# A change to a kernel

A Trainium2 kernel in raw Bass. Each change is traced through the code before it is run; then its result is given, and at the end why.

## The inputs

From the reference program:

~~~python
kernel_name = 'mk_gnn_preln_d2_gnn_r64_59b6d0'
~~~

The reference program's inputs, by name, type and shape:

~~~text
x: float32 [100000, 64]
src: int32 [50000]
dst: int32 [50000]
edge_attr_32: float32 [50000, 32]
L0_gnn_u: float32 [16, 1]
L0_gnn_W1: float32 [97, 128]
L0_gnn_b1: float32 [128]
L0_gnn_W2: float32 [128, 64]
L0_gnn_b2: float32 [64]
L1_gnn_W: float32 [64, 64]
L1_gnn_b: float32 [64]
~~~

## The kernel

This version passes the check below. Parts that the changes do not touch are left out, as marked.

~~~python
from contextlib import ExitStack
import concourse.bass as bass
from concourse import mybir
F32 = mybir.dt.float32
I32 = mybir.dt.int32
U32 = mybir.dt.uint32
BF16 = mybir.dt.bfloat16
F16 = mybir.dt.float16
ALU = mybir.AluOpType
ACT = mybir.ActivationFunctionType
AX = mybir.AxisListType
P = 128
N = 100000
E = 50000
FE = 32
D = 64
HID = 128
EPS = 1e-5
COLS = 512
POS = P * COLS
BT = 4
BLK = BT * P
BLOCKS = -(-E // BLK)
PAIRS = BLOCKS // 2
STEP = 1024
UNIT = 128
PER = 8
WP = 112
CONST = (125, 122)
AHEAD = 2
REC = 98
KEY = 96
GROUPS = 800
SPAN = 12
LAST = BLOCKS * PER
PAD = GROUPS * UNIT
DUMMY = STEP
ROWS = BLOCKS * STEP + DUMMY
HALF_E = E // 2
LOW = 15
SPLIT = 507 * P
LOW_TOP = SPLIT + 255
HIGH_ADD = 2 ** 16 + 256 - SPLIT
BIG = 3.4028e38
XRING = 8
HRING = 2
RRING = 4
WRING = 4
ORING = 3
SRC_REC, SRC_WIN, SRC_HOT, SRC_EXP, SRC_ADD, SRC_PUT = 2, 5, 7, 8, 9, 11
DST_TAKE, DST_CONV, DST_UP, DST_REC, DST_WIN, DST_HOT, DST_EXP, DST_ADD, DST_PUT = 2, 3, 4, 5, 9, 11, 12, 13, 15
# ... lines 52 to 54 left out
def valid(n):
    return 0 <= n < BLOCKS
def build(nc, x, src, dst, edge_attr, u, W1, b1, W2, b2, W, b, out):
    T = nc.dram_tensor("node_table", [ROWS, D], F32).ap()
    rows_src = nc.dram_tensor("rows_src", [3, POS], F32).ap()
    rows_dst = nc.dram_tensor("rows_dst", [1, POS], F32).ap()
    recs = [nc.dram_tensor(f"records{s}", [(BLOCKS + 1) * BLK, REC], F32).ap() for s in range(2)]
    with ExitStack() as ctx:
        def sb(name, shape, dt=F32):
            return ctx.enter_context(nc.sbuf_tensor(name, shape, dt))
        def ps(name, shape):
            return ctx.enter_context(nc.psum_tensor(name, shape, F32))
        def sem(name):
            return ctx.enter_context(nc.semaphore(name))
        def several(name, k):
            return [sem(f"{name}_{b_}") for b_ in range(k)]
        def two(name):
            return several(name, 2)
# ... lines 73 to 104 left out
        wd = sb("wd", [P, 2, D])
# ... lines 106 to 156 left out
        wrong = sb("wrong", [P, 6])
        wrong1 = sb("wrong1", [P, 1])
        fast = sb("fast", [1, 1], I32)
        xa = [sb(f"xa{b_}", [P, BT, D]) for b_ in range(XRING)]
        source_i = sb("source_i", [P, BT], I32)
        stage_i = sb("stage_i", [P, BT], I32)
        c_rows = [sb(f"c_rows{b_}", [96, 2 * BLK]) for b_ in range(2)]
        feats = [sb(f"feats{b_}", [96, BLK]) for b_ in range(2)]
        carry = sb("carry", [96, 1])
        hid = [sb(f"hid{b_}", [P, BLK]) for b_ in range(2)]
        rec = [sb(f"rec{b_}", [P, BT, REC]) for b_ in range(RRING)]
        win = [sb(f"win{b_}", [P, 8, REC]) for b_ in range(WRING)]
        rest = [sb(f"rest{b_}", [P, BT, D]) for b_ in range(2)]
        rel = [sb(f"rel{b_}", [P, 8, 2], BF16) for b_ in range(2)]
        oneh = [[sb(f"oneh{s}_{b_}", [P, *shape, UNIT], BF16) for b_ in range(HRING)] for s, shape in enumerate(((PER // 2, 3), (PER,)))]
        din = [sb(f"din{b_}", [P, 2, BLK]) for b_ in range(2)]
        dout = [sb(f"dout{b_}", [P, 2, BLK]) for b_ in range(ORING)]
        stat = [sb(f"stat{b_}", [P, BT, 6]) for b_ in range(2)]
        mv = [sb(f"mv{b_}", [P, BT, 2]) for b_ in range(2)]
        sd = [sb(f"sd{b_}", [P, BT]) for b_ in range(2)]
        rstd = [sb(f"rstd{b_}", [P, BT]) for b_ in range(2)]
        nmr = [sb(f"nmr{b_}", [P, BT]) for b_ in range(2)]
        hn = [sb(f"hn{b_}", [P, BT, D]) for b_ in range(2)]
        agg = [sb(f"agg{b_}", [P, 2 * P]) for b_ in range(2)]
        whole = sb("whole", [P, BT, D])
        part = sb("part", [P, BT, D])
        gagg = sb("gagg", [D + 1, BLK])
        p_g = [ps(f"p_g{b_}", [P, BLK]) for b_ in range(2)]
        p_z = [ps(f"p_z{b_}", [P, BLK]) for b_ in range(2)]
        p_m = [ps(f"p_m{b_}", [P, BLK]) for b_ in range(2)]
        p_t = ps("p_t", [P, COLS])
        p_u = ps("p_u", [P, COLS])
        p_e = [[p_t, p_u], [p_t, p_u, p_z[1]]]
        p_d = [p_m, [p_m[0], p_m[1], p_z[0]]]
        p_s = [(p_t, p_u), p_m]
        s_w = sem("weights_loaded")
        s_const = sem("constants_made")
        s_pool = sem("pool_step")
        s_v = sem("vector_step")
        s_src = sem("src_loaded")
        s_pad = sem("pads_set")
        s_dpad = sem("dst_pads_set")
        s_dstl = sem("dst_loaded")
        s_dplane = sem("dst_planes")
        s_dturn = sem("dst_turned")
        s_dcols = sem("dst_columns")
        s_bound = sem("bounds_made")
        s_signs = sem("signs_summed")
        s_above = sem("above_made")
        s_near = sem("dst_starts_read")
        s_rows1 = sem("dst_starts_checked")
        s_base = sem("starts_summed")
        s_wrong = sem("wrong_counted")
        s_wsum = sem("wrong_summed")
        s_fast = sem("choice_made")
        table_ok = sem("table_ok")
        s_tail = sem("tail_filled")
        s_tt = two("to_turn")
        s_pt = two("pe_turned")
        s_pw = sem("pe_weights")
        s_flip = sem("flips_counted")
        s_keys = sem("keys_made")
        s_gi = sem("gather_indices_ready")
        s_col = sem("sorted_columns_copied")
        s_row = sem("rows_ready")
        s_rw = sem("rows_written")
        s_wts = sem("weights_ready")
        pool_blocks = sem("pool_blocks")
        pe_blocks = sem("pe_blocks")
        sp_steps = sem("sp_steps")
        s_r0 = sem("r0_ready")
        s_preset = sem("windows_preset")
        s_start = sem("src_starts_ready")
        gathered = several("gathered", XRING)
        rows_in = two("rows_in")
        scaled, turned, scanned, feats_ok = sem("scaled"), sem("turned"), sem("scanned"), sem("feats_ok")
        z_ok, hid_ok, m_ok = sem("z_ok"), sem("hid_ok"), sem("m_ok")
        upper_ok, rest_ok, middle_ok, lower_ok = sem("upper_ok"), sem("rest_ok"), sem("middle_ok"), sem("lower_ok")
        rec_out = several("rec_out", RRING)
        win_in = several("win_in", WRING)
        rel_ok, hot_ok, expanded, added = sem("rel_ok"), sem("hot_ok"), sem("expanded"), sem("added")
        d_in = [two(f"dense_in{s}") for s in range(2)]
        d_out = [several(f"dense_out{s}", ORING) for s in range(2)]
        stat_ok, var_ok, sd_ok, rstd_ok = sem("stat_ok"), sem("var_ok"), sem("sd_ok"), sem("rstd_ok")
        norm_ok, h_ok, ht_ok, hts_ok = sem("norm_ok"), sem("h_ok"), sem("ht_ok"), sem("hts_ok")
        g_dense_in, g_dense_ok, g_dense_out = two("g_dense_in"), two("g_dense_ok"), two("g_dense_out")
        g_row_in, g_row_ok, g_sent = two("g_row_in"), two("g_row_ok"), two("g_sent")
        g_pad, g_dst_in, g_rows_stored = sem("g_pad"), sem("g_dst_in"), sem("g_rows_stored")
        g_edge, g_source, g_x = sem("g_edge"), sem("g_source"), sem("g_x")
        g_stat, g_var, g_sd, g_rstd = sem("g_stat"), sem("g_var"), sem("g_sd"), sem("g_rstd")
        g_part = sem("g_part")
        g_norm, g_h, g_ht, g_c = sem("g_norm"), sem("g_h"), sem("g_ht"), sem("g_c")
        g_agg, g_carry, g_y, g_rec, g_stored = sem("g_agg"), sem("g_carry"), sem("g_y"), sem("g_rec"), sem("g_stored")
        turn_from, moves = [], 9 * 10 // 2
        for k in range(10, 17):
            turn_from.append(moves % 2)
            moves += 1 + (k - 9)
            turn_from.append(moves % 2)
            moves += 9
        key_tiles = [kb, ka]
        sorted_in, spare = key_tiles[moves % 2], key_tiles[1 - moves % 2]
        block = ctx.enter_context(nc.Block())
        def as_row(c):
            return c.rearrange("(a n) -> a n", a=1)
        def as_rows(c):
            return c.rearrange("(p j) -> p j", j=COLS)
        def words(tile):
            return tile[:, :, :].rearrange("p s w -> p (s w)").bitcast(BF16).rearrange("p (s w) -> p s w", w=2 * REC)
        def win_count(k):
            return sum(16 * PER // (2 if j < BLOCKS else 1) for j in range(k % WRING, k + 1, WRING))
        def delta(k):
            side, n = divmod(k, BLOCKS)
            return p_d[side][n % len(p_d[side])][:, 0:BT * D].rearrange("p (t d) -> p t d", d=D)
        high_half = [t[:, :, :].rearrange("p t d -> p (t d)").bitcast(BF16).rearrange("p (t d w) -> p t d w", t=BT, w=2)[:, :, :, 1] for t in rest]
        rec_words, win_words = [words(t) for t in rec], [words(t) for t in win]
        def rows_of(table, side, k):
            at = table[STEP * 2 * k:STEP * (2 * k + 2), :]
            if side == 0:
                return at.rearrange("(b p t) d -> p b (t d)", b=2, p=P)
            return at.rearrange("(s p) d -> p s d", p=P)
        def looped_rows(table, m):
            return table[bass.ds(STEP * m, STEP), :].rearrange("(q p t) d -> p q (t d)", p=P, t=2)
        def buf_rows(tile, b_=0):
            return tile[:, b_, :].rearrange("p (q r) -> p q r", q=4)
        def pair_rows(tile, side):
            if side == 0:
                return tile[:, :, :]
            return tile[:, :, :].rearrange("p b (s d) -> p (b s) d", d=D)
        left = N - (BLOCKS - 1) * STEP - 512
        def rec_rows(side, n, width=REC):
            return recs[side][BLK * n:BLK * (n + 1), :].rearrange("(p t) r -> p (t r)", t=BT)
        @block.sync
        def _(sp):
# ... lines 290 to 296 left out
            for to, of in ((0, 0), (1, 2), (2, 1)):
                sp.dma_start(w1_s[FE * to:FE * (to + 1), :], W1[FE * of:FE * (of + 1), :]).then_inc(s_w, 16)
            sp.dma_start(w1u[:, :], W1[96, :].rearrange("(p a) -> p a", a=1)).then_inc(s_w, 16)
            sp.dma_start(b1_s[:, :], b1.rearrange("(p a) -> p a", a=1)).then_inc(s_w, 16)
# ... lines 301 to 315 left out
            for s in range(2):
                sp.dma_start(recs[s][BLOCKS * BLK:, :].rearrange("(p t) r -> p (t r)", t=BT), pad_rec[:, 0:BT * REC]).then_inc(s_tail, 16)
            for t in (T, out):
                sp.dma_start(t[BLOCKS * STEP:ROWS, :].rearrange("(p c) d -> p (c d)", p=P), pad_rec[:, :]).then_inc(s_tail, 16)
            def store_row(r, tile, nth):
                sp.wait_ge(s_row, nth)
                sp.dma_start(as_rows(rows_src[r]), tile[:, :]).then_inc(s_rw, 16)
# ... lines 323 to 326 left out
            def windows(side, m):
# ... lines 328 to 334 left out
                if g >= WRING:
                    sp.wait_ge(expanded, g - WRING + 1)
                for q in range(PER // 2):
                    if side == 0:
                        sp.dma_start(win[g % WRING][0:WP, 2 * q:2 * q + 2, :],
                                     recs[side][bass.ds(at[2 * q], 2 * WP), :].rearrange("(a p) r -> p a r", a=2)).then_inc(win_in[g % WRING], 16)
                    else:
                        sp.dma_start(win[g % WRING][0:WP, q, :], recs[side][bass.ds(at[q], WP), :]).then_inc(win_in[g % WRING], 16)
            def load_dense(side, k, table):
                if k >= 2 or side == 1:
                    sp.wait_ge(added, BLOCKS * side + max(2 * k - 2, 0))
                if side == 0 and k == PAIRS - 1:
                    sp.dma_start(din[k % 2][:, 0, :], x[STEP * 2 * k:STEP * (2 * k + 1), :].rearrange("(p t) d -> p (t d)", p=P)).then_inc(d_in[side][k % 2], 16)
                    sp.dma_start(din[k % 2][0:(N - STEP * (2 * k + 1)) // 8, 1, :], x[STEP * (2 * k + 1):N, :].rearrange("(p t) d -> p (t d)", t=8)).then_inc(d_in[side][k % 2], 16)
                else:
                    sp.dma_start(pair_rows(din[k % 2], side), rows_of(table, side, k)).then_inc(d_in[side][k % 2], 16)
            def store_dense(side, k, table):
                sp.wait_ge(added, BLOCKS * side + 2 * k + 2)
                sp.dma_start(rows_of(table, side, k), pair_rows(dout[k % ORING], side)).then_inc(d_out[side][k % ORING], 16)
            for k in range(2):
                for r in range(3):
                    sp.dma_start(c_rows[k][FE * r:FE * (r + 1), :],
                                 rows_src[r, 2 * BLK * k:2 * BLK * (k + 1)].partition_broadcast(FE)).then_inc(rows_in[k], 16)
            for n in range(BLOCKS + SRC_PUT + 2):
                if n == SRC_WIN:
                    sp.wait_ge(s_preset, WRING)
                    sp.wait_ge(s_tail, 64)
                    sp.wait_ge(s_start, 1)
# ... lines 363 to 368 left out
            for b_ in range(ORING):
                sp.wait_ge(d_out[0][b_], 16 * ((PAIRS - 1 - b_) // ORING + 1))
            sp.sem_inc(table_ok, 1)
            sp.wait_ge(s_fast, 1)
            with sp.If(sp.value_load(fast[0:1, 0:1], min_val=0, max_val=1)):
# ... lines 374 to 380 left out
                for b_ in range(ORING):
                    sp.wait_ge(d_out[1][b_], 16 * ((PAIRS - 1 - b_) // ORING + 1))
            with sp.Else():
                def dense(side, table, to):
                    def step(n):
                        if table is x and isinstance(n, int):
                            sp.dma_start(buf_rows(din[0])[:, 0:2],
                                         x[N - left - 512:N - left, :].rearrange("(q p t) d -> p q (t d)", q=2, t=2)).then_inc(g_dense_in[side], 16)
                            sp.dma_start(buf_rows(din[0])[0:left // 2, 2], x[N - left:N, :].rearrange("(p t) d -> p (t d)", t=2)).then_inc(g_dense_in[side], 16)
                        else:
                            sp.dma_start(buf_rows(din[0]), looped_rows(table, n)).then_inc(g_dense_in[side], 16)
                        sp.wait_ge(g_dense_ok[side], n + 1)
                        sp.dma_start(looped_rows(to, n), buf_rows(dout[0])).then_inc(g_dense_out[side], 16)
                        sp.wait_ge(g_dense_out[side], 16 * (n + 1))
                        sp.sem_inc(sp_steps, 1)
# ... lines 396 to 398 left out
                def load_records(side):
                    with nc.sync.Fori(0, BLOCKS) as n:
                        if side == 0:
                            sp.dma_start(rec[0][:, :, :].rearrange("p t r -> p (t r)"),
                                         recs[side][bass.ds(BLK * n, BLK), :].rearrange("(p t) r -> p (t r)", t=BT)).then_inc(g_row_in[side], 16)
                        else:
                            sp.dma_start(rec[0][:, :, 0:D], recs[side][bass.ds(BLK * n, BLK), 0:D].rearrange("(p t) d -> p t d", t=BT)).then_inc(g_row_in[side], 16)
                        sp.wait_ge(g_sent[side], 16 * BT * (n + 1))
                        sp.sem_inc(sp_steps, 1)
# ... lines 408 to 422 left out
                with nc.sync.Fori(0, BLOCKS) as n:
                    sp.dma_start(c_rows[0][0:D, 0:BLK], rows_dst[0, bass.ds(BLK * n, BLK)].partition_broadcast(D)).then_inc(g_c, 16)
                    sp.wait_ge(g_rec, n + 1)
                    sp.dma_start(recs[1][bass.ds(BLK * n, BLK), 0:D].rearrange("(p t) d -> p t d", t=BT), whole[:, :, :]).then_inc(g_stored, 16)
                    sp.wait_ge(g_stored, 16 * (n + 1))
                    sp.sem_inc(sp_steps, 1)
                load_records(1)
        @block.gpsimd
        def _(pool):
            g = nc.gpsimd
            step = [0]
            def link(ins):
                step[0] += 1
                ins.then_inc(s_pool, 1)
                pool.wait_ge(s_pool, step[0])
# ... lines 438 to 502 left out
            def gather_attr(n):
                if n >= XRING:
                    pool.wait_ge(turned, n - XRING + 1)
                for t in range(BT):
                    g.indirect_dma_start(
                        out=xa[n % XRING][:, t, 0:FE], out_offset=None, in_=edge_attr,
                        in_offset=bass.IndirectOffsetOnAxis(ap=gi[0][:, BT * n + t:BT * n + t + 1], axis=0)).then_inc(gathered[n % XRING], 16)
            def gather_x(n):
                k = BLOCKS + n
                if n < XRING:
                    pool.wait_ge(turned, k - XRING + 1)
                else:
                    pool.wait_ge(h_ok, n - XRING + 1)
                for t in range(BT):
                    g.indirect_dma_start(
                        out=xa[k % XRING][:, t, :], out_offset=None, in_=T,
                        in_offset=bass.IndirectOffsetOnAxis(ap=gi[1][:, BT * n + t:BT * n + t + 1], axis=0)).then_inc(gathered[k % XRING], 16)
# ... lines 520 to 529 left out
                def scatter(side, table):
                    with g.Fori(0, BLOCKS) as n:
                        pool.wait_ge(g_row_ok[side], n + 1)
                        pool.sem_inc(pool_blocks, 1)
                        for t in range(BT):
                            g.indirect_dma_start(
                                out=table, out_offset=bass.IndirectOffsetOnAxis(ap=stage_i[:, t:t + 1], axis=0),
                                in_=whole[:, t, :], in_offset=None, compute_op=ALU.add).then_inc(g_sent[side], 16)
                    pool.wait_ge(g_sent[side], 16 * BT * BLOCKS)
# ... lines 539 to 556 left out
            def count_below(plane):
                for k in range(SPAN):
                    last = s.activation(sign_out[:, :], plane[:, :], ACT.Sign, bias=bound[:, k:k + 1], scale=-1.0,
                                        accum_out=signs[:, k:k + 1])
                    last.then_inc(s_signs, 1)
                    signs_n[0] += 1
                    if k < SPAN - 1:
                        act.wait_ge(s_signs, signs_n[0])
# ... lines 565 to 577 left out
            def scale_attr(n):
                act.wait_ge(gathered[n % XRING], 16 * BT * (n // XRING + 1))
                for t in range(BT):
                    last = s.activation(xa[n % XRING][:, t, FE:2 * FE], xa[n % XRING][:, t, 0:FE], ACT.Copy,
                                        scale=share[:, BT * n + t:BT * n + t + 1])
                last.then_inc(scaled, 1)
            def upper_windows(m):
                g = BLOCKS + m
                starts = start_row[1][0:1, PER * m + PER // 2:PER * (m + 1)]
                _, at = nc.values_load_multi_w_load_instructions(starts, engines=[mybir.EngineType.Activation], min_val=0, max_val=E,
                                                                 skip_runtime_bounds_check_because="each start is a count of rows, lowered to its limit on the chip")
                for n in range(AHEAD + 1) if m == 0 else [min(m + AHEAD, BLOCKS - 1)]:
                    stored = BLOCKS + n
                    act.wait_ge(rec_out[stored % RRING], 16 * (stored // RRING + 1))
                act.wait_ge(expanded, g - WRING + 1)
                for q in range(PER // 2):
                    s.dma_start(win[g % WRING][0:WP, PER // 2 + q, :], recs[1][bass.ds(at[q], WP), :]).then_inc(win_in[g % WRING], 16)
            def load_rows(k):
                act.wait_ge(feats_ok, 2 * k - 2)
                for r in range(3):
                    s.dma_start(c_rows[k % 2][FE * r:FE * (r + 1), :],
                                rows_src[r, 2 * BLK * k:2 * BLK * (k + 1)].partition_broadcast(FE)).then_inc(rows_in[k % 2], 16)
            def hidden(n):
                act.wait_ge(z_ok, n + 1)
                if n >= 2:
                    act.wait_ge(m_ok, n - 1)
                s.activation(hid[n % 2][:, :].rearrange("p (t n) -> p n t", n=P), p_z[n % 2][:, :].rearrange("p (n t) -> p n t", t=BT),
                             ACT.Relu, bias=bias_z[:, :]).then_inc(hid_ok, 1)
            def upper(k):
                act.wait_ge(m_ok, k + 1)
                if k >= RRING:
                    act.wait_ge(rec_out[k % RRING], 16 * (k // RRING))
                s.copy(rec_words[k % RRING][:, :, 0:D], delta(k)).then_inc(upper_ok, 1)
            def middle(side, n):
                k = BLOCKS * side + n
                act.wait_ge(rest_ok, k + 1)
                s.copy(rec[k % RRING][:, :, KEY], rn[side][:, BT * n:BT * (n + 1)])
                s.copy(rec_words[k % RRING][:, :, D:2 * D], high_half[k % 2]).then_inc(middle_ok, 1)
            def store_rec(side, n):
                k = BLOCKS * side + n
                act.wait_ge(middle_ok, k + 1)
                act.wait_ge(lower_ok, k + 1)
                s.dma_start(rec_rows(side, n), rec[k % RRING][:, :, :].rearrange("p t r -> p (t r)")).then_inc(rec_out[k % RRING], 16)
            def from_columns(to, of):
                return s.copy(to[:, :].rearrange("c (n t) -> c t n", t=BT), of[:, :].rearrange("c (t n) -> c t n", n=P))
# ... lines 623 to 648 left out
            def deviation(n):
                act.wait_ge(var_ok, n + 1)
                s.activation(sd[n % 2][:, :], mv[n % 2][:, :, 1], ACT.Sqrt, bias=eps_t[:, :]).then_inc(sd_ok, 1)
            def normalize(n):
                k = BLOCKS + n
                act.wait_ge(norm_ok, n + 1)
                if n >= 2:
                    act.wait_ge(ht_ok, n - 1)
                for t in range(BT):
                    last = s.activation(hn[n % 2][:, t, :], xa[k % XRING][:, t, :], ACT.Relu,
                                        bias=nmr[n % 2][:, t:t + 1], scale=rstd[n % 2][:, t:t + 1])
                last.then_inc(h_ok, 1)
            def take_turned(n):
                act.wait_ge(ht_ok, n + 1)
                if n >= 2:
                    act.wait_ge(m_ok, BLOCKS + n - 1)
                s.copy(agg[n % 2][:, :], p_g[n % 2][:, 0:2 * P]).then_inc(hts_ok, 1)
# ... lines 666 to 692 left out
        def _(dve):
            step = [0]
            v = nc.vector
            def link(ins):
                step[0] += 1
                ins.then_inc(s_v, 1)
                dve.wait_ge(s_v, step[0])
# ... lines 700 to 708 left out
            def halves_first():
                link(v.tensor_scalar(half_a[:, :].rearrange("p (q n) -> p q n", n=P), flip[:, 6:7, :].to_broadcast([P, BT, P]), -0.5, 0.5, ALU.mult, ALU.add))
            def row_of_empty():
                dve.wait_ge(s_w, 192)
                link(v.scalar_tensor_tensor(bias_z[:, :], w1u[:, :], u_s[:, 0:1], b1_s[:, :], ALU.mult, ALU.add))
                v.tensor_scalar(r0[:, :], bias_z[:, :].to_broadcast([P, P]), 0.0, None, ALU.max).then_inc(s_r0, 1)
                v.tensor_scalar(relub[:, :], b_bc[:, :], 0.0, None, ALU.max)
            def weights_turned():
                dve.wait_ge(s_pw, 1)
                v.tensor_scalar(c_neg[:, :], p_g[0][:, 0:D], -1.0, None, ALU.mult)
                v.tensor_copy(wb_s[0:D, :], p_g[1][0:D, 0:D])
                for h in range(2):
                    v.tensor_copy(wd[D * h:D * (h + 1), h, :], p_g[1][D * h:D * (h + 1), 0:D])
                link(v.tensor_tensor(c_bc[:, :], p_g[0][:, 0:D], b2_bc[:, :], ALU.add))
            def positions():
                v.tensor_copy(pos_f[:, :], pos_i[:, :])
                link(v.tensor_scalar(srcs_i[:, :], pos_i[:, :], DUMMY - 1, None, ALU.bitwise_and))
                link(v.tensor_scalar(dummy_f[:, :], srcs_i[:, :], float(BLOCKS * STEP), None, ALU.add))
                link(v.tensor_scalar(next_pos[:, :], pos_f[:, :], 1.0, None, ALU.add))
            def three_parts(row, at):
                link(v.tensor_copy(part_b[0][:, :], row[:, :]))
                link(v.tensor_tensor(part_f[0][:, :], row[:, :], part_b[0][:, :], ALU.subtract))
                link(v.tensor_copy(part_b[1][:, :], part_f[0][:, :]))
                link(v.tensor_tensor(part_f[1][:, :], part_f[0][:, :], part_b[1][:, :], ALU.subtract))
                link(v.tensor_scalar(part_f[1][:, :], part_f[1][:, :], ident[:, at + 2:at + 3], None, ALU.mult))
                link(v.scalar_tensor_tensor(part_f[2][:, :], part_b[1][:, :], ident[:, at + 1:at + 2], part_f[1][:, :], ALU.mult, ALU.add))
                link(v.scalar_tensor_tensor(part_f[1][:, :], part_b[0][:, :], ident[:, at + 0:at + 1], part_f[2][:, :], ALU.mult, ALU.add))
            def constant_c():
                three_parts(c_neg, 0)
                link(v.tensor_copy(nc3[:, :, :], part_f[1][:, :].unsqueeze(1).to_broadcast([P, BT, D])))
            def constant_b2():
                three_parts(c_bc, CONST[0])
                link(v.tensor_copy(c3[0][:, :], part_f[1][:, :]))
            def constant_b():
                three_parts(b_bc, CONST[1])
                link(v.tensor_tensor(c3[1][:, :], part_f[1][:, :], c3[0][:, :], ALU.add))
                for s in range(2):
                    link(v.reduce_sum(mask[s][:, :], ident[:, CONST[s]:CONST[s] + 3], AX.X))
                v.tensor_copy(rowmax[:, :], eps_t[:, :]).then_inc(s_wts, 1)
            def bounds(first_node_i):
                link(v.tensor_scalar(low_node_i[:, 0:1], first_node_i, 7, None, ALU.logical_shift_right))
                link(v.tensor_copy(low_node[:, :], low_node_i[:, 0:1]))
                link(v.tensor_scalar(bound_u[:, :], span_f[:, :], low_node[:, 0:1], None, ALU.add))
                v.tensor_scalar(bound[:, :], bound_u[:, :], float(UNIT), UNIT / 2 - 0.5, ALU.mult, ALU.add).then_inc(s_bound, 1)
            def rows_above():
                for k in range(SPAN):
                    v.tensor_scalar(above[:, k, :], group_of[:, :], bound_u[:, k:k + 1], None, ALU.is_gt)
                dve.wait_ge(s_signs, SPAN * 2)
                link(v.tensor_scalar(less[:, 1:SPAN + 1], signs[:, :], 0.5, COLS / 2, ALU.mult, ALU.add))
                v.tensor_tensor(in_group[:, :], less[:, 1:SPAN + 1], less[:, 0:SPAN], ALU.subtract).then_inc(s_above, 1)
# ... lines 759 to 802 left out
            def permute(tile, up, down):
                v.tensor_scalar(tm[:, :].bitcast(I32), tile[:, :], 2 ** down - 1, up, ALU.bitwise_and, ALU.logical_shift_left)
                link(v.tensor_scalar(td[:, :].bitcast(I32), tile[:, :], down, 2 ** up - 1, ALU.logical_shift_right, ALU.bitwise_and))
                link(v.scalar_tensor_tensor(tile[:, :], tile[:, :], -1024, tm[:, :].bitcast(I32), ALU.bitwise_and, ALU.bitwise_or))
                link(v.tensor_tensor(tile[:, :], tile[:, :], td[:, :].bitcast(I32), ALU.bitwise_or))
            def encode():
                v.tensor_scalar(td[:, :], node_i[:, :], 2.0, float(HIGH_ADD - LOW_TOP), ALU.mult, ALU.add)
                link(v.tensor_scalar(ka[:, :], node_i[:, :], -1.0, float(LOW_TOP), ALU.mult, ALU.add))
                link(v.scalar_tensor_tensor(tm[:, :], node_i[:, :], float(SPLIT), td[:, :], ALU.is_ge, ALU.mult))
                link(v.tensor_tensor(kb[:, :].bitcast(I32), ka[:, :], tm[:, :], ALU.add))
                link(v.scalar_tensor_tensor(ka[:, :].bitcast(I32), kb[:, :].bitcast(I32), LOW, low_i[:, :], ALU.logical_shift_left, ALU.bitwise_or))
                link(v.tensor_scalar(kb[:, :], ka[:, :], psign[:, :], None, ALU.mult))
            def pairs(tile, d):
                w = tile[:, :].rearrange("p (n t d) -> p n t d", t=2, d=d)
                return w[:, :, 0, :], w[:, :, 1, :]
            def mirror(tile, m):
                w = tile[:, :].rearrange("p (n m) -> p n m", m=m)
                return w[:, :, 0:m // 2], w[:, :, m // 2:m][:, :, ::-1]
            def sort(to_turn, turned_by, beside=lambda t: None):
                keys = [kb, ka]
                half = [half_a, half_b]
                first_b, apart_b = tm[:, :].bitcast(BF16)[:, 0:COLS], td[:, :].bitcast(BF16)[:, 0:COLS]
                def finish(ins, last):
                    if last:
                        ins.then_inc(to_turn, 1)
                    else:
                        link(ins)
                def exchange(view, arg, of=None, last=False):
                    lo, hi = view(keys[0] if of is None else of, arg)
                    to_lo, to_hi = view(keys[1], arg)
                    if of is not None:
                        link(v.tensor_copy(to_hi, hi))
                        hi = to_hi
                    v.tensor_tensor(to_lo, lo, hi, ALU.max)
                    finish(v.tensor_tensor(to_hi, lo, hi, ALU.min), last)
                    keys.reverse()
                def exchange_halves(d, of=None, half_of=None, last=False, turned_next=False):
                    lo, hi = pairs(keys[0] if of is None else of, d)
                    to_lo, to_hi = pairs(keys[1], d)
# ... lines 842 to 887 left out
            def to_columns(tile, turned_):
                return v.tensor_copy(tile[:, :].rearrange("c (n t) -> c t n", t=BT),
                                     turned_[:, :].rearrange("c (t n) -> c t n", n=P))
            def decode(side):
# ... lines 892 to 902 left out
                if side == 1:
                    dve.wait_ge(s_pt[side], 15)
                    to_columns(gi[side], p_t).then_inc(s_gi, 1)
            def prepare(side, ka, kb):
                dve.wait_ge(s_pt[side], 16)
# ... lines 908 to 911 left out
                if side == 0:
# ... lines 913 to 919 left out
                    v.tensor_tensor_scan(pmax[0:1, 1:P + 1], row_f[0:1, 0:P], row_f[0:1, 0:P], 0.0,
                                         ALU.max, ALU.max).then_inc(s_tt[side], 1)
                v.tensor_tensor(ends[:, 0:COLS - 1], nodef[:, 0:COLS - 1], nodef[:, 1:COLS], ALU.not_equal)
                link(v.tensor_tensor(ends[:, COLS - 1:COLS], nodef[:, COLS - 1:COLS], side_in[:, 1:2], ALU.not_equal))
# ... lines 924 to 950 left out
            def scans(n):
# ... lines 952 to 962 left out
                v.tensor_tensor_scan(f[64:96, :], c[64:96, at:at + BLK], p_g[n % 2][0:32, :], first[64:96],
                                     ALU.min, ALU.max).then_inc(feats_ok, 1)
            def remainder(k):
                dve.wait_ge(upper_ok, k + 1)
                if k >= 2:
                    dve.wait_ge(middle_ok, k - 1)
                v.tensor_tensor(rest[k % 2][:, :, :], delta(k), rec_words[k % RRING][:, :, 0:D], ALU.subtract).then_inc(rest_ok, 1)
            def lower(k):
                dve.wait_ge(rest_ok, k + 1)
                v.tensor_tensor(rec_words[k % RRING][:, :, 2 * D:3 * D], rest[k % 2][:, :, :], high_half[k % 2], ALU.subtract).then_inc(lower_ok, 1)
            def relative(side, m):
                k = BLOCKS * side + m
                dve.wait_ge(win_in[k % WRING], win_count(k))
                if side == 1:
                    v.tensor_tensor(rel[k % 2][0:WP, :, :], win[k % WRING][0:WP, :, KEY].unsqueeze(2).to_broadcast([WP, PER, 2]),
                                    base_f[0:WP, PER * m:PER * (m + 1)].unsqueeze(2).to_broadcast([WP, PER, 2]), ALU.subtract).then_inc(rel_ok, 1)
                    return
                v.tensor_tensor(rel[k % 2][0:WP, :, :].rearrange("p (q a) i -> p q a i", a=2),
                                win[k % WRING][0:WP, :, KEY].rearrange("p (q a) -> p q a", a=2).unsqueeze(3).to_broadcast([WP, PER // 2, 2, 2]),
                                base_f[0:WP, PER * m:PER * (m + 1):2].unsqueeze(2).unsqueeze(3).to_broadcast([WP, PER // 2, 2, 2]),
                                ALU.subtract).then_inc(rel_ok, 1)
            def onehots(side, m):
                k = BLOCKS * side + m
                if m >= HRING:
                    dve.wait_ge(expanded, k - HRING + 1)
                dve.wait_ge(rel_ok, k + 1)
                hot, near = oneh[side][m % HRING], rel[k % 2][0:WP, :, :].rearrange("p (q a) i -> p q a i", a=2)
                nodes, loads = node_of[0:WP, :].rearrange("p (n i) -> p n i", i=2), PER // 2
                if side == 1:
                    v.tensor_tensor(hot[0:WP, :, :].rearrange("p s (n i) -> p s n i", i=2),
                                    nodes[:, 0:UNIT // 2, :].unsqueeze(1).to_broadcast([WP, PER, UNIT // 2, 2]),
                                    rel[k % 2][0:WP, :, :].unsqueeze(2).to_broadcast([WP, PER, UNIT // 2, 2]), ALU.is_equal).then_inc(hot_ok, 1)
                    return
                v.tensor_tensor(hot[0:WP, :, 0:2, :].rearrange("p q s (n i) -> p q (s n) i", i=2),
                                nodes.unsqueeze(1).to_broadcast([WP, loads, UNIT, 2]),
                                near[:, :, 0, :].unsqueeze(2).to_broadcast([WP, loads, UNIT, 2]), ALU.is_equal)
                v.tensor_tensor(hot[0:WP, :, 2, :].rearrange("p q (n i) -> p q n i", i=2),
                                nodes[:, UNIT // 2:UNIT, :].unsqueeze(1).to_broadcast([WP, loads, UNIT // 2, 2]),
                                near[:, :, 1, :].unsqueeze(2).to_broadcast([WP, loads, UNIT // 2, 2]), ALU.is_equal).then_inc(hot_ok, 1)
            def add_dense(side, m):
                k, pair_, b_ = BLOCKS * side + m, m // 2, m % 2
                dve.wait_ge(expanded, k + 1)
                if b_ == 0:
                    dve.wait_ge(d_in[side][pair_ % 2], 16 * (pair_ // 2 + 1) + (16 if side == 0 and pair_ == PAIRS - 1 else 0))
                    if pair_ >= ORING:
                        dve.wait_ge(d_out[side][pair_ % ORING], 16 * (pair_ // ORING))
                to = p_e[side][m % len(p_e[side])]
                if side == 0:
                    ins = v.tensor_tensor(dout[pair_ % ORING][:, b_, :], to[:, :], din[pair_ % 2][:, b_, :], ALU.add)
                else:
                    ins = v.scalar_tensor_tensor(dout[pair_ % ORING][:, b_, :], to[:, :], 0.0, din[pair_ % 2][:, b_, :], ALU.max, ALU.add)
                ins.then_inc(added, 1)
            for n in range(BLOCKS + SRC_ADD):
                if valid(n):
                    scans(n)
                if valid(n - SRC_ADD):
                    add_dense(0, n - SRC_ADD)
                if valid(n - SRC_HOT):
                    relative(0, n - SRC_HOT)
                if valid(n - SRC_REC):
                    remainder(n - SRC_REC)
                if valid(n - SRC_REC):
                    lower(n - SRC_REC)
                if valid(n - SRC_HOT):
                    onehots(0, n - SRC_HOT)
                if n == 1:
                    rows_above()
                if n == 2:
                    group_starts()
                    v.reduce_sum(wrong1[:, :], wrong[:, :], AX.X).then_inc(s_wrong, 1)
                if n == 4:
                    dve.wait_ge(s_wsum, 1)
                    v.tensor_scalar(fast[:, :], p_u[0:1, COLS - 1:COLS], 0.0, None, ALU.is_equal).then_inc(s_fast, 1)
            dve.wait_ge(table_ok, 1)
            dve.wait_ge(s_fast, 1)
            links = step[0]
            with dve.If(dve.value_load(fast[0:1, 0:1], min_val=0, max_val=1)):
                def moments(n):
                    k = BLOCKS + n
                    dve.wait_ge(gathered[k % XRING], 16 * BT * (k // XRING + 1))
                    for t in range(BT):
                        last = v.bn_stats(stat[n % 2][:, t, :], xa[k % XRING][:, t, :])
                    last.then_inc(stat_ok, 1)
                    dve.wait_ge(stat_ok, n + 1)
                    for t in range(BT):
                        last = v.bn_aggr(mv[n % 2][:, t, :], stat[n % 2][:, t, :])
                    last.then_inc(var_ok, 1)
                def norm(n):
                    dve.wait_ge(sd_ok, n + 1)
                    if n >= 2:
                        dve.wait_ge(h_ok, n - 1)
                    v.reciprocal(rstd[n % 2][:, :], sd[n % 2][:, :]).then_inc(rstd_ok, 1)
                    dve.wait_ge(rstd_ok, n + 1)
                    v.scalar_tensor_tensor(nmr[n % 2][:, :], mv[n % 2][:, :, 0], -1.0, rstd[n % 2][:, :],
                                           ALU.mult, ALU.mult).then_inc(norm_ok, 1)
# ... lines 1058 to 1072 left out
            with dve.Else():
                step[0] = links
                dve.wait_ge(s_col, 2)
                def dense(side, row):
                    def step(n, parts=1):
                        dve.wait_ge(g_dense_in[side], 16 * (n + parts))
                        v.tensor_tensor(dout[0][:, 0, :].rearrange("p (q d) -> p q d", d=D),
                                        din[0][:, 0, :].rearrange("p (q d) -> p q d", d=D),
                                        row[:, :].unsqueeze(1).to_broadcast([P, 2 * BT, D]), ALU.add).then_inc(g_dense_ok[side], 1)
                        dve.wait_ge(g_dense_out[side], 16 * (n + 1))
                        v.tensor_copy(rowmax[:, :], eps_t[:, :])
                    with v.Fori(0, BLOCKS - 1) as n:
                        step(n)
                    step(BLOCKS - 1, parts=2 if side == 0 else 1)
                def stage_rows(side):
                    with v.Fori(0, BLOCKS) as n:
                        dve.wait_ge(g_row_in[side], 16 * (n + 1))
                        if side == 0:
                            v.tensor_tensor(part[:, :, :], rec_words[0][:, :, 0:D], rec_words[0][:, :, D:2 * D], ALU.add).then_inc(g_part, 1)
                            dve.wait_ge(g_part, n + 1)
                            v.tensor_tensor(whole[:, :, :], part[:, :, :], rec_words[0][:, :, 2 * D:3 * D], ALU.add)
                        else:
                            v.tensor_copy(whole[:, :, :], rec[0][:, :, 0:D])
                        v.tensor_copy(stage_i[:, :], sx[:, bass.ds(BT * n, BT)]).then_inc(g_row_ok[side], 1)
                        dve.wait_ge(g_sent[side], 16 * BT * (n + 1))
                        v.tensor_copy(rowmax[:, :], eps_t[:, :])
# ... lines 1099 to 1111 left out
                with v.Fori(0, BLOCKS) as n:
# ... lines 1113 to 1131 left out
                    dve.wait_ge(g_agg, n + 1)
                    v.tensor_copy(carry[0:D, :], gagg[0:D, BLK - 1:BLK]).then_inc(g_carry, 1)
                    dve.wait_ge(g_y, n + 1)
                    v.scalar_tensor_tensor(whole[:, :, :], p_m[0][:, 0:BT * D].rearrange("p (t d) -> p t d", d=D), 0.0,
                                           relub[:, :].unsqueeze(1).to_broadcast([P, BT, D]),
                                           ALU.max, ALU.subtract).then_inc(g_rec, 1)
                    dve.wait_ge(g_stored, 16 * (n + 1))
                    v.tensor_copy(rowmax[:, :], eps_t[:, :])
# ... lines 1140 to 1143 left out
        def _(pe):
            mm = nc.tensor.matmul
            tr = nc.tensor.transpose
            pe.wait_ge(s_const, 1)
            def turn(to, of):
                for q in range(BT):
                    last = tr(to[:, q * P:(q + 1) * P], of[:, q * P:(q + 1) * P], ident[:, :])
                return last
            def turn_columns(to, of):
                for t in range(BT):
                    last = tr(to[:, t * P:(t + 1) * P], of[:, t::BT], ident[:, :])
                return last
            def sum_starts(side, nth):
                pe.wait_ge(s_above, nth)
                for h, row in enumerate(p_s[side]):
                    for k in range(SPAN):
                        last = mm(row[0:1, 0:400], in_group[:, k:k + 1], above[:, k, 400 * h:400 * (h + 1)],
                                  start=k == 0, stop=k == SPAN - 1)
                last.then_inc(s_base, 1)
            def sort_turns(to_turn, turned_by, between):
                for t, which in enumerate(turn_from):
                    pe.wait_ge(to_turn, t + 1)
                    last = turn(p_t, key_tiles[which])
                    if t == 13:
                        last = turn(p_u, hb)
                    last.then_inc(turned_by, 1)
                    between(t)
            pe.wait_ge(s_dplane, 1)
            turn_columns(p_z[0], ds_f)
            turn_columns(p_z[1], dn_f).then_inc(s_dturn, 1)
            def between_turns(t):
                if t == 7:
                    sum_starts(1, 1)
                elif t == 5:
                    pe.wait_ge(s_r0, 1)
                    mm(p_g[0][:, 0:D], r0[:, :], w2_s[:, :], start=True, stop=True)
                    tr(p_g[1][:, 0:D], w_s[:, :], ident[0:D, 0:D]).then_inc(s_pw, 1)
            def index_turns(side):
                pe.wait_ge(s_tt[side], 15)
                turn_columns(p_t, gidx_f).then_inc(s_pt[side], 1)
                pe.wait_ge(s_tt[side], 16)
                mm(p_u[:, 258:259], shifted[:, 0:P], side_out[:, 0:1], start=True, stop=True)
                mm(p_u[:, 259:260], shifted[:, 2:P + 2], side_out[:, 1:2], start=True, stop=True).then_inc(s_pt[side], 1)
            sort_turns(s_tt[0], s_pt[0], between_turns)
            index_turns(0)
            pe.wait_ge(s_tt[0], 17)
            tr(p_u[0:1, 0:P], rowmax[:, :], ident[:, :]).then_inc(s_pt[0], 1)
            pe.wait_ge(s_tt[0], 18)
            mm(p_u[:, 256:257], pmax[0:1, 0:P], one[0:1, 0:1], start=True, stop=True).then_inc(s_pt[0], 1)
            pe.wait_ge(s_tt[0], 19)
            turn_columns(p_u, ha).then_inc(s_pt[0], 1)
            pe.wait_ge(s_tt[0], 20)
            pe.wait_ge(s_gi, 1)
# ... lines 1197 to 1199 left out
            pe.wait_ge(s_dcols, 1)
            def keep_busy(bank):
                for h in range(2):
                    mm(bank[:, :], one_b[:, :], one_b[:, :].unsqueeze(1).to_broadcast([P, BT, P]), start=True, stop=True)
            def turn_attr(n):
                pe.wait_ge(scaled, n + 1)
                if n >= 2:
                    pe.wait_ge(feats_ok, n - 1)
                for t in range(BT):
                    last = tr(p_g[n % 2][0:2 * FE, t::BT], xa[n % XRING][:, t, :], ident[:, :])
                last.then_inc(turned, 1)
            def layer1(n):
                if n >= 2:
                    pe.wait_ge(hid_ok, n - 1)
                    keep_busy(p_z[n % 2])
                pe.wait_ge(feats_ok, n + 1)
                mm(p_z[n % 2][:, :], w1_s[:, :], feats[n % 2][:, :], start=True, stop=True).then_inc(z_ok, 1)
            def layer2(n):
                pe.wait_ge(hid_ok, n + 1)
                if n >= 2:
                    pe.wait_ge(rest_ok, n - 1)
                mm(p_m[n % 2][:, 0:BT * D], one_b[0:3, :], nc3[0:3, :, :].rearrange("p q d -> p (q d)"), start=True, stop=False)
                for t in range(BT):
                    last = mm(p_m[n % 2][:, D * t:D * (t + 1)], hid[n % 2][:, P * t:P * (t + 1)], w2_s[:, :], start=False, stop=t == BT - 1)
                last.then_inc(m_ok, 1)
            def expand(side, m):
                k = BLOCKS * side + m
                ring = p_e[side]
                to = ring[m % len(ring)]
                if side == 1 or m >= 2:
                    pe.wait_ge(added, max(k - len(ring) + 1, BLOCKS * side))
                    if side == 0:
                        keep_busy(to)
                pe.wait_ge(hot_ok, k + 1)
                if side == 1:
                    for s in range(PER):
                        for w in range(3):
                            last = mm(to[:, D * s:D * (s + 1)], oneh[1][m % HRING][:, s, :], win_words[k % WRING][:, s, D * w:D * (w + 1)],
                                      start=w == 0, stop=w == 2)
                    last.then_inc(expanded, 1)
                    return
                for q in range(PER // 2):
                    for t, parts in enumerate((((0, 0),), ((1, 0), (2, 1)))):
                        for j, (s, a) in enumerate(parts):
                            for w in range(3):
                                last = mm(to[:, (2 * q + t) * D:(2 * q + t + 1) * D], oneh[side][m % HRING][:, q, s, :],
                                          win_words[k % WRING][:, 2 * q + a, D * w:D * (w + 1)],
                                          start=j == 0 and w == 0, stop=j == len(parts) - 1 and w == 2)
                last.then_inc(expanded, 1)
            turn_attr(0)
            for n in range(BLOCKS + SRC_EXP):
                if valid(n + 1):
                    turn_attr(n + 1)
                if n == 2:
                    sum_starts(0, 2)
                if n == 4:
                    pe.wait_ge(s_wrong, 1)
                    mm(p_u[0:1, COLS - 1:COLS], wrong1[:, 0:1], one[:, 0:1], start=True, stop=True).then_inc(s_wsum, 1)
                if valid(n - SRC_EXP):
                    expand(0, n - SRC_EXP)
                if valid(n - 1):
                    layer2(n - 1)
                if valid(n):
                    layer1(n)
            pe.wait_ge(s_fast, 1)
            with pe.If(pe.value_load(fast[0:1, 0:1], min_val=0, max_val=1)):
                def turn_h(n):
                    pe.wait_ge(h_ok, n + 1)
                    if n >= 2:
                        pe.wait_ge(hts_ok, n - 1)
                    for h in range(2):
                        last = tr(p_g[n % 2][:, P * h:P * (h + 1)], hn[n % 2][:, 2 * h:2 * h + 2, :].rearrange("p t d -> p (t d)"), ident[:, :])
                    last.then_inc(ht_ok, 1)
                def conv(n):
                    k = BLOCKS + n
                    pe.wait_ge(hts_ok, n + 1)
                    pe.wait_ge(rest_ok, max(k - 2, BLOCKS))
                    for h in range(2):
                        last = mm(p_d[1][n % 3][:, P * h:P * (h + 1)], agg[n % 2][:, P * h:P * (h + 1)], wd[:, :, :].rearrange("p t d -> p (t d)"),
                                  start=True, stop=True)
                    last.then_inc(m_ok, 1)
                for n in range(BLOCKS + DST_EXP):
                    if valid(n - DST_EXP):
                        expand(1, n - DST_EXP)
                    if valid(n - DST_CONV):
                        conv(n - DST_CONV)
                    if valid(n - 1):
                        turn_h(n - 1)
            with pe.Else():
                sort_turns(s_tt[1], s_pt[1], lambda t: None)
                index_turns(1)
                pe.wait_ge(s_tt[1], 17)
                turn_columns(p_t, sorted_in)
                turn_columns(p_u, spare).then_inc(s_pt[1], 1)
                with nc.tensor.Fori(0, BLOCKS) as n:
                    pe.wait_ge(g_h, n + 1)
                    pe.sem_inc(pe_blocks, 1)
                    for t in range(BT):
                        last = tr(p_g[0][0:D, t::BT], hn[0][:, t, :], ident[:, :])
                    last.then_inc(g_ht, 1)
                    pe.wait_ge(g_agg, n + 1)
                    for t in range(BT):
                        last = mm(p_m[0][:, D * t:D * (t + 1)], gagg[0:D + 1, t::BT], wb_s[:, :], start=True, stop=True)
                    last.then_inc(g_y, 1)
_INS = ['x', 'src', 'dst', 'edge_attr_32', 'L0_gnn_u', 'L0_gnn_W1', 'L0_gnn_b1', 'L0_gnn_W2', 'L0_gnn_b2',
        'L1_gnn_W', 'L1_gnn_b']
def kernel(**inputs):
# ... lines 1307 to 1312 left out
    for name in _INS:
        a = _np.ascontiguousarray(inputs[name])
        arrays[f"in_{name}_dram"] = a
        args.append(nc.dram_tensor(f"in_{name}_dram", a.shape, _mybir.dt.from_np(a.dtype), kind="ExternalInput").ap())
    args.append(nc.dram_tensor("out_dram", (ROWS, D), _mybir.dt.float32, kind="ExternalOutput").ap())
# ... lines 1318 to 1321 left out
~~~

## The check

Each version is built for the chip and then run in the instruction-level simulator with its race detector on. The run must end, and the outputs must be finite and agree with the reference within bounds. A version can fail by a data race, a semaphore race, a deadlock, NaN or inf, wrong values, a read of memory that it has not written, or a refusal by the build. The simulator fills memory that was never written with NaN and refuses most reads of bytes that still belong to an earlier tile. The race detector takes semaphore waits and drains, with what follows from them, as order. Queue order serves between TensorE's matmuls and transposes, except in the row-tile case below; on another engine it does not order a compute instruction's write after an earlier compute instruction's read, whatever the distance. It also counts as data races, when nothing orders them, two engines on one PSUM bank and 32-partition quadrant, reads included; two matmuls from different row tiles of one tiling mode into one bank and quadrant; and two Pool instructions in which different Q7 cores both read or both write the same 16 partitions, the cores being counted from each operand's start partition. A wait on an engine's compute instruction covers its earlier compute instructions. Most reads of SBUF or PSUM bytes last written under another tensor's name are refused, padding included.

## Change 1, to the kernel above

~~~diff
--- before.py
+++ after.py
@@ -178,6 +178,7 @@
         nmr = [sb(f"nmr{b_}", [P, BT]) for b_ in range(2)]
         hn = [sb(f"hn{b_}", [P, BT, D]) for b_ in range(2)]
         agg = [sb(f"agg{b_}", [P, 2 * P]) for b_ in range(2)]
+        pair_sum = sb("pair_sum", [P, BLK])
         whole = sb("whole", [P, BT, D])
         part = sb("part", [P, BT, D])
         gagg = sb("gagg", [D + 1, BLK])
@@ -186,8 +187,8 @@
         p_m = [ps(f"p_m{b_}", [P, BLK]) for b_ in range(2)]
         p_t = ps("p_t", [P, COLS])
         p_u = ps("p_u", [P, COLS])
-        p_e = [[p_t, p_u], [p_t, p_u, p_z[1]]]
-        p_d = [p_m, [p_m[0], p_m[1], p_z[0]]]
+        p_e = [[p_t, p_u], [(p_t, p_u), (p_z[0], p_z[1])]]
+        p_d = [p_m, p_m]
         p_s = [(p_t, p_u), p_m]
         s_w = sem("weights_loaded")
         s_const = sem("constants_made")
@@ -235,6 +236,7 @@
         rec_out = several("rec_out", RRING)
         win_in = several("win_in", WRING)
         rel_ok, hot_ok, expanded, added = sem("rel_ok"), sem("hot_ok"), sem("expanded"), sem("added")
+        words_added = sem("words_added")
         d_in = [two(f"dense_in{s}") for s in range(2)]
         d_out = [several(f"dense_out{s}", ORING) for s in range(2)]
         stat_ok, var_ok, sd_ok, rstd_ok = sem("stat_ok"), sem("var_ok"), sem("sd_ok"), sem("rstd_ok")
@@ -1010,7 +1012,19 @@
                 if side == 0:
                     ins = v.tensor_tensor(dout[pair_ % ORING][:, b_, :], to[:, :], din[pair_ % 2][:, b_, :], ALU.add)
                 else:
-                    ins = v.scalar_tensor_tensor(dout[pair_ % ORING][:, b_, :], to[:, :], 0.0, din[pair_ % 2][:, b_, :], ALU.max, ALU.add)
+                    sums = [pair_sum[:, 4 * D * h:4 * D * (h + 1)].rearrange("p (s d) -> p s d", d=D) for h in range(2)]
+                    parts = [bank[:, :].rearrange("p (s w d) -> p s w d", w=2, d=D) for bank in to]
+                    if m >= 1:
+                        dve.wait_ge(added, k)
+                    for h in range(2):
+                        last = v.tensor_copy(sums[h], parts[h][:, :, 1, :])
+                    last.then_inc(words_added, 1)
+                    dve.wait_ge(words_added, 2 * m + 1)
+                    for h in range(2):
+                        last = v.tensor_tensor(sums[h], parts[h][:, :, 0, :], sums[h], ALU.add)
+                    last.then_inc(words_added, 1)
+                    dve.wait_ge(words_added, 2 * m + 2)
+                    ins = v.scalar_tensor_tensor(dout[pair_ % ORING][:, b_, :], pair_sum[:, :], 0.0, din[pair_ % 2][:, b_, :], ALU.max, ALU.add)
                 ins.then_inc(added, 1)
             for n in range(BLOCKS + SRC_ADD):
                 if valid(n):
@@ -1233,9 +1247,9 @@
                 pe.wait_ge(hot_ok, k + 1)
                 if side == 1:
                     for s in range(PER):
-                        for w in range(3):
-                            last = mm(to[:, D * s:D * (s + 1)], oneh[1][m % HRING][:, s, :], win_words[k % WRING][:, s, D * w:D * (w + 1)],
-                                      start=w == 0, stop=w == 2)
+                        bank, at = to[s // 4], 2 * D * (s % 4)
+                        mm(bank[:, at:at + 2 * D], oneh[1][m % HRING][:, s, :], win_words[k % WRING][:, s, 0:2 * D], start=True, stop=False)
+                        last = mm(bank[:, at:at + D], oneh[1][m % HRING][:, s, :], win_words[k % WRING][:, s, 2 * D:3 * D], start=False, stop=True)
                     last.then_inc(expanded, 1)
                     return
                 for q in range(PER // 2):
@@ -1273,9 +1287,9 @@
                 def conv(n):
                     k = BLOCKS + n
                     pe.wait_ge(hts_ok, n + 1)
-                    pe.wait_ge(rest_ok, max(k - 2, BLOCKS))
+                    pe.wait_ge(rest_ok, max(k - 1, BLOCKS))
                     for h in range(2):
-                        last = mm(p_d[1][n % 3][:, P * h:P * (h + 1)], agg[n % 2][:, P * h:P * (h + 1)], wd[:, :, :].rearrange("p t d -> p (t d)"),
+                        last = mm(p_d[1][n % 2][:, P * h:P * (h + 1)], agg[n % 2][:, P * h:P * (h + 1)], wd[:, :, :].rearrange("p t d -> p (t d)"),
                                   start=True, stop=True)
                     last.then_inc(m_ok, 1)
                 for n in range(BLOCKS + DST_EXP):
~~~

### Trace

1. Hunks in order.
   - `pair_sum` is a new SBUF tensor `[P, BLK]` in F32, 2 KiB per partition.
   - `p_e[1]` becomes two bank pairs, `(p_t, p_u)` and `(p_z[0], p_z[1])`. `p_d[1]` becomes `p_m`, two banks instead of three.
   - `words_added` is a new semaphore.
   - `add_dense` on side 1 now does two copies, two adds and the final max/add through `pair_sum`.
   - `expand` on side 1 writes 2*D columns with words 0 and 1, then adds word 2 onto the first D.
   - `conv` waits for `rest_ok` at k - 1 and writes bank `n % 2`.

2. Bank layout. PSUM holds `p_g` 2, `p_z` 2, `p_m` 2, `p_t` and `p_u`: eight tensors of 512 fp32, eight banks, with none added. For s = 0..7, `to[s // 4]` with `at = 128 * (s % 4)` gives columns 0, 128, 256, 384. The last write ends at 512, inside the bank. Each matmul has 128 output columns, within the limit of one bank.

3. Do the accumulation bits survive the new start pattern? For s = 0, `mm(bank[:, at:at + 2 * D], ..., start=True, stop=False)` clears the bank's bits, overwrites columns 0..127 and sets their bits. The next matmul, `start=False`, touches columns 0..63, whose bits are set, so it adds word 2 to word 0. Columns 64..127 keep word 1. For s = 1, start clears all bits of the bank but not the data (the Trainium skill, PSUM page), and the s = 0 group never adds again. s = 3 is the same at 384. s = 4 moves to the second bank and repeats. The second half of each slot gets no matmul with stop. That page measures `last_mm` as having no effect, and `layer2` already ends its stop on only the last 64 of 256 columns. Values are complete at the last matmul.

4. The moving operand. `words` turns REC = 98 fp32 into 196 bf16. Columns 0:64, 64:128 and 128:192 are the three words, and KEY at fp32 96 is bf16 192..193, which no slice reaches. `0:2 * D` is contiguous over words 0 and 1. The stationary `oneh[1][m % HRING][:, s, :]` is the same 128 by 128 bf16. The bytes read per slot are exactly those that the three old matmuls read, on the same partitions, so no unwritten byte is newly read.

5. Does the DVE side recombine them correctly? `parts` views 512 columns as `(s w d)` with w = 2, d = 64, hence s = 4. `parts[h][:, :, 1, :]` is word 1 and `[:, :, 0, :]` is words 0 + 2. `sums[0]` is `pair_sum` columns 0..255 for s = 0..3, and `sums[1]` is 256..511 for s = 4..7. This equals the old layout `D * s`. The result is (w0 + w2) + w1 in fp32 instead of a chain in one bank, a rounding-level difference. Then max with 0.0 and adding `din` is as before.

6. Legality. The copy takes one PSUM input to SBUF. The add takes one PSUM input and one SBUF input, so the limit of one PSUM tensor input per VectorE instruction holds. The last op has two SBUF inputs, both starting at partition 0, so the different-quadrant hang does not arise. All operands are fp32.

7. Order on `pair_sum`. m = 0: nothing used it before, and the copies write it. `words_added` reaches 1 and the wait is `2 * m + 1` = 1. The in-place adds follow, it reaches 2, and the wait is 2. Then the final op reads it and raises `added` to BLOCKS + 1 = 99. m = 1: `dve.wait_ge(added, k)` with k = 99 needs m = 0's final read, so the copies may overwrite. `words_added` goes 3, 4 with waits 3, 4. m = 50: waits 101 and 102, after `added` >= 148. m = 97: waits 195 and 196. The increment sits on the second of two instructions, and a wait covers the earlier one. Only DVE increments and waits on this semaphore, each wait before the next increment, so no other increment can satisfy one. It exists only in the If branch, outside any run-time loop, so no reuse of counts arises.

8. Does PE overwrite a pair that DVE still reads? `pe.wait_ge(added, max(k - len(ring) + 1, BLOCKS * side))` now has len 2. For m = 2, k = 100, it waits 99, which is m = 0's final op. That op comes after the wait at `words_added` 2, hence after every PSUM read of m = 0. m = 3 waits 100, covering m = 1 on `p_z`. m = 97 waits 194, covering m = 95. While DVE reads one pair, PE writes the other, so there is no bank shared at the same time.

9. First uses in side 1. m = 0 on `p_t` and `p_u` waits `added` >= 98, all of side 0. The `fast` read of `p_u` precedes it, since PE waits `s_fast`. m = 1 on `p_z`: last used by `layer1` and read by ACT in `hidden`. `layer2(97)` waited `hid_ok` >= 98 on PE itself, so those reads have ended. `keep_busy` on `p_z` is side-0 work on the same PE queue. The old use of `p_z[0]` by conv is gone.

10. `conv` with two banks. n = 0 and n = 1 wait `rest_ok` >= 98, covering all side-0 remainders. n = 2, k = 100, waits 99, which is remainder(98), side-1 block 0, the last reader of `p_m[0]`. `remainder` waits `upper_ok` k + 1 first, so ACT's read of that bank is also over. n = 97 waits 194, covering index 193, block 95, on `p_m[1]`. `delta` uses `len(p_d[side])` = 2 and picks the same bank.

11. Could the tighter rings deadlock? conv(i) runs in PE trip i + 3 and needs remainder(i - 2), which DST_REC = 5 places in DVE trip i + 3. That needs upper(i - 2), DST_UP = 4, ACT trip i + 2, after conv(i - 2) in PE trip i + 1. Its `middle_ok` need is block i - 4. DVE's other work of that trip needs expand(i - 10), PE trip i + 2, and for norm the older h blocks, whose turns are also in earlier PE trips. expand(1, j) in PE trip j + 12 needs add_dense(j - 2), DVE trip j + 11 by DST_ADD = 13, which needs expand(j - 2) in PE trip j + 10. Every dependence leads to earlier PE work. The side-1 loops of DVE and ACT are left out, but the stage constants give these distances.

12. `dout` and `din`. The waits on `d_in` and `d_out` still precede the final op, and `store_dense` still waits `added`, which the final op raises. The semaphores named in the printed lines come to about 124 with the new one, below the 256 on the core, of which some are reserved. SBUF grows by 2 KiB. The total cannot be formed from the printed allocations.

13. Weighing. The riskiest new access is PE's rewrite of a bank pair two blocks later, closed by the wait on `added` at k - 1, with `words_added` ordering the DVE reads before it. The accumulation bits and layout also hold. No fault follows, and the forecast is a pass, with the remaining doubt in the unseen SBUF total and the left-out loops.

Verdict before the run: it passes the check (chance of passing: 88 in 100).

### Result

The version passed the check. It also gave the right result on a Trainium2 chip.

## Why change 1 passed

A near version failed with a data race:

~~~text
RaceCondition: Single-core race (core 0)
WRITE(pair_sum) without proper synchronization with prior op READ(pair_sum) which is DVE instruction #3134, but this WRITE is only synchronized with DVE instructions through #3133.
Prior Instruction I-23235 : DVE TensorScalarPtr wait:S[words_added]>=192 out=[dt.float32@dout2_set+512:[[1024, 128], [1, 512]]] in=[dt.float32@pair_sum_set:[[512, 128], [1, 512]], 0, dt.float32@din1_set+512:[[1024, 128], [1, 512]]] op0=AluOpType.max reverse0=False op1=AluOpType.add reverse1=False apply_transpose=False is_tensor_scalar_addr=False is_scalar_tensor_tensor=True is_tensor_tensor_scan=False negate_second_output=False  update:S[added]++1
[cut]
~~~

From that version to this one:

~~~diff
--- before.py
+++ after.py
@@ -1015,4 +1015,6 @@
                     sums = [pair_sum[:, 4 * D * h:4 * D * (h + 1)].rearrange("p (s d) -> p s d", d=D) for h in range(2)]
                     parts = [bank[:, :].rearrange("p (s w d) -> p s w d", w=2, d=D) for bank in to]
+                    if m >= 1:
+                        dve.wait_ge(added, k)
                     for h in range(2):
                         last = v.tensor_copy(sums[h], parts[h][:, :, 1, :])
~~~

The place most likely to break is the reuse of the single buffer `pair_sum` from one block to the next. Block m ends with a `scalar_tensor_tensor` that reads `pair_sum[:, :]`. Block m + 1 begins with `v.tensor_copy(sums[h], parts[h][:, :, 1, :])`, which writes it. The waits on `words_added` order only the steps inside a block. The final op raises `added` instead, so they do not cover it.

The near version lacks `if m >= 1: dve.wait_ge(added, k)`. Its message names the prior read: a DVE op that waits `S[words_added]>=192`. Since 2m + 2 = 192, that is m = 95, and `dout2` and `din1` fit `pair_` = 47. The unordered write is likely a copy of block 96; its instruction is cut from the message. It was synchronized only through #3133, while the read is #3134.

In this version block 96 has k = 194 and waits for `added` >= 194, which block 95's final op supplies. The deciding rule is the stated check: outside TensorE, queue order does not order a compute instruction's write after an earlier compute instruction's read.

The other new reuse is on PE. `expand` waits for `added` at k - 1, and `conv` waits for `rest_ok` at k - 1, matching rings of two.

The trace in hindsight. The forecast was right. Step 7 decided it: it places `dve.wait_ge(added, k)` between the final read of one block and the copies of the next, which is exactly the line that the near version lacks. Steps 8 and 10 close the shorter PSUM rings, and steps 3 to 5 close the bits and the layout. One detail of step 2 is false: not each matmul has 128 output columns, since the matmul for word 2 writes only D = 64, which also fits the bank. The verdict does not depend on it, and the other steps hold. The recounts agree: 98 blocks, `added` 194 for m = 97, `rest_ok` 194 for n = 97, and 124 semaphores.

Step 11 rests partly on the left-out side-1 loops of DVE and ACT, and step 12 on an SBUF total that cannot be formed. The passing run settles both: no deadlock arose and the space sufficed. The separate run on the chip also gave the right result.

To carry over. When a change adds one scratch buffer that a Vector-engine sequence rewrites for every block, check that before the first write of the next block there is a wait from which the completion of the last reader of the previous block follows (on a semaphore raised by that reader or by a later compute instruction), or an explicit drain, not only waits on semaphores raised by steps before that reader.
